# A change to a kernel

A Trainium2 kernel in raw Bass for eight cores. Each change is traced through the code before it is run; then its result is given, and at the end why.

## The inputs

From the reference program:

~~~python
kernel_name = 'mk_dlrm_tower_d1_rec_r8_d5b4e5'
~~~

The reference program's inputs, by name, type and shape, before any split over the cores:

~~~text
dense_ctx: float32 [2048, 16]
ids: int32 [2048, 32]
tbl_0: float32 [1000, 32]
tbl_1: float32 [1000, 32]
tbl_2: float32 [1000, 32]
tbl_3: float32 [125000, 32]
tbl_4: float32 [1000, 32]
tbl_5: float32 [125000, 32]
tbl_6: float32 [1000, 32]
tbl_7: float32 [12500, 32]
tbl_8: float32 [1000, 32]
tbl_9: float32 [125000, 32]
tbl_10: float32 [12500, 32]
tbl_11: float32 [12500, 32]
tbl_12: float32 [125000, 32]
tbl_13: float32 [1000, 32]
tbl_14: float32 [12500, 32]
tbl_15: float32 [125000, 32]
tbl_16: float32 [125000, 32]
tbl_17: float32 [12500, 32]
tbl_18: float32 [1250, 32]
tbl_19: float32 [125000, 32]
tbl_20: float32 [1250, 32]
tbl_21: float32 [12500, 32]
tbl_22: float32 [12500, 32]
tbl_23: float32 [1000, 32]
tbl_24: float32 [1250, 32]
tbl_25: float32 [1250, 32]
tbl_26: float32 [1000, 32]
tbl_27: float32 [1250, 32]
tbl_28: float32 [1000, 32]
tbl_29: float32 [1000, 32]
tbl_30: float32 [1250, 32]
tbl_31: float32 [1000, 32]
W_top1: float32 [145, 512]
b_top1: float32 [512]
W_top2: float32 [512, 256]
b_top2: float32 [256]
W_top3: float32 [256, 1]
L0_rec_W0: float32 [128, 1024]
L0_rec_b0: float32 [128]
L0_rec_W1: float32 [128, 2048]
L0_rec_b1: float32 [128]
L0_rec_W2: float32 [1, 2048]
L0_rec_b2: float32 [1]
~~~

## The kernel

This version passes the check below. Parts that the changes do not touch are left out, as marked.

~~~python
import numpy as np
import concourse.bass as bass
from concourse import mybir
from contextlib import ExitStack
F32 = mybir.dt.float32
F32R = mybir.dt.float32r
I32 = mybir.dt.int32
ALU = mybir.AluOpType
ACT = mybir.ActivationFunctionType
AX = mybir.AxisListType
CORES = 8
B, F, D = 2048 // CORES, 32, 32
O = 128
H = O // 2
DENSE, HID1, HID2 = 16, 512, 256
T = 512
SB = T // D
NQ = B // SB
QUAD = 4
NK = NQ // QUAD
REP = 128 // F
ROT_PAIRS = F // REP // 2
GATHERS = SB * F // 128
SHIFT_S, SHIFT_HALF = 4, F // 2
SHIFT0 = [t % 4 + SHIFT_HALF * (t // 4) for t in range(2 * ROT_PAIRS)]
ROT = 2 * ROT_PAIRS
W0_TILES, W1_TILES, W2_TILES = 4, 16, QUAD
W1_SPLIT = W1_TILES // 2 + 2
AHEAD = 2
STREAM = [("L1", 0, 0), ("L1", 0, 1), ("L1", 1, 0), ("L1", 1, 1), ("L0", 0, 0), ("L1", 2, 0), ("L1", 2, 1), ("L0", 1, 0),
          ("L1", 3, 0), ("L1", 3, 1)]
def forms_of(entry):
    kind, u, half = entry
    return "split" if kind == "L1" and half == 1 and u >= 1 else "whole"
P_RING, PART_RING = 8, 4
X_RING, XG_RING, XQ_RING, XREP_RING, DIRECT_RING = 3, 4, 3, 2, 3
LOW_BACK = 2
AT_Z0, AT_Z1 = 3, 6
AT_H1LO, AT_DIRECT = 7, 7
AT_V = 7
AT_X_MAIN = 9
Z2_PRODUCT, Z2_SUM, Z2_OUT = (1, 3), (1, 5), (1, 6)
WARM_UP = 10
TOP_LOAD_STEP = 2
XS_AT = {0: [3], 1: [6], 3: [8], 4: [9], 5: [10, 11], 6: [12], 7: [13], 8: [14], 9: [15]}
XS_LATE = {0: [4, 5], 1: [7]}
XQ_AT = {1: [0, 1, 2, 3, 4, 5], 2: [6, 7], 4: [8], 5: [9], 6: [10, 11], 7: [12], 8: [13], 9: [14], 10: [15]}
def gather_after(q, g):
    if q < QUAD:
        return None if q < 3 else 1 + g // 2
    n = (q - QUAD) * GATHERS + g
    return 2 + 7 * n // 8 if q < 2 * QUAD else 20 + 2 * (n - QUAD * GATHERS)
TO_HID1, TO_HID2, TO_Y = [(13, 9), (14, 1), (14, 2), (14, 3)], (15, 3), (15, 5)
HID1_OUT, HID2_OUT, Y_OUT = {(14, 3): (0, 1), (14, 7): (2, 3)}, (15, 6), (15, 7)
MLP_BLOCKS = [(0, 3 * QUAD * SB), (3 * QUAD * SB, B)]
LAST_B = MLP_BLOCKS[-1][1] - MLP_BLOCKS[-1][0]
class Slot:
    def __init__(self, entry, step, at):
        (self.kind, self.u, self.half), maker = entry
        self.split = maker == "split"
        self.step, self.at = step, at
        self.q = step + AHEAD if self.kind == "L0" else step
def all_slots():
    layer0, layer1 = ([k for k in STREAM if k[0] == kind] for kind in ("L0", "L1"))
    slots = [Slot((e, forms_of(e)), step, i) for step in range(-AHEAD, 0) for i, e in enumerate(layer0)]
    for q in range(NQ):
        stream = STREAM if q + AHEAD < NQ else layer1
        slots += [Slot((e, forms_of(e)), q, at) for at, e in enumerate(stream)]
    part = 0
    for n, x in enumerate(slots):
        x.n = n + 1
        part += x.split
        x.part = part
    return slots
SLOTS = all_slots()
STEPS = {q: [x for x in SLOTS if x.step == q] for q in range(-AHEAD, NQ)}
PARTS = [x for x in SLOTS if x.split]
FIRST_L1 = next(x.n for x in SLOTS if x.kind == "L1")
def slot_of(kind, q, u, half=0):
    return next(x for x in SLOTS if (x.kind, x.q, x.u, x.half) == (kind, q, u, half))
def last_of(kind, q):
    return [x for x in SLOTS if (x.kind, x.q) == (kind, q)][-1]
def windows(xs, q, first, rows):
    return bass.AP(tensor=xs.tensor, offset=xs.offset + (2 * F * q + first) * T,
                   ap=[[T, F], [SHIFT_S * T, REP], [1, rows * T]])
def scratch_rows(xs, q, n):
    return bass.AP(tensor=xs.tensor, offset=xs.offset + 2 * F * q * T + GATHERS * D * n,
                   ap=[[T, F], [F * T, 2], [1, GATHERS * D]])
def px_unit(q):
    return q if q < QUAD else QUAD - 1 + q // QUAD
def last_chunk(unit):
    return unit if unit < QUAD else QUAD * (unit - QUAD + 2) - 1
PX_AT = {(0, 6): 2, (1, 6): 3, **{(QUAD * k - AHEAD, 8): QUAD - 1 + k for k in range(1, NK)}}
def build(nc, table, ids, dense_ctx, w0_d, w0x_d, w1_d, w2_d, bias_d, ones_d,
          W_top1, b_top1, W_top2, b_top2, W_top3, out):
    ctx = ExitStack()
    with ctx:
        def sb(name, shape, dt=F32):
            return ctx.enter_context(nc.sbuf_tensor(name, shape, dt))
        def ps(name, shape):
            return ctx.enter_context(nc.psum_tensor(name, shape, F32))
        def sem(name):
            return ctx.enter_context(nc.semaphore(name))
        xs = nc.dram_tensor("x_scratch", (NQ, 2 * F, T), F32).ap()
        ids_t = sb("ids_t", [128, NQ * GATHERS + 1], I32)
        idx, base = ids_t[:, 0:NQ * GATHERS], ids_t[:, NQ * GATHERS:NQ * GATHERS + 1]
        XG = sb("XG", [128, XG_RING, GATHERS * D])
        XQ, XQrot = sb("XQ", [128, XQ_RING, T]), sb("XQrot", [128, T])
        xrep = sb("xrep", [128, XREP_RING, T])
        xrot = sb("xrot", [128, X_RING, ROT, T])
        hT_rows = sb("hT_rows", [128, T])
        hT = hT_rows[0:H, :]
        hrep = sb("hrep", [128, 2, 2, T])
        P = sb("P", [128, P_RING, 2, T])
        Phi, Plo = sb("Phi", [128, PART_RING, 2, T], F32R), sb("Plo", [128, PART_RING, 2, T], F32R)
        PX = sb("PX", [128, T])
# ... lines 117 to 121 left out
        ones = sb("ones", [128, QUAD])
        z2m = sb("z2m", [128, NK, QUAD, SB // REP, REP])
        feat = sb("feat", [128, B])
        w0x = sb("w0x", [128, 2, 4, 128])
        w0x_sum, w0x_low = sb("w0x_sum", [128, 4, 128]), sb("w0x_low", [128, 2, 128])
        W0xhi, W0xmix = sb("W0xhi", [128, 4, 128], F32R), sb("W0xmix", [128, 2, 128], F32R)
        W0f, W1f = sb("W0f", [128, W0_TILES, 128]), sb("W1f", [128, W1_TILES, 128])
# ... lines 129 to 131 left out
        bias = sb("bias", [128, 3])
# ... lines 133 to 139 left out
        ones_row, y_last = sb("ones_row", [1, LAST_B]), sb("y_last", [LAST_B, 1])
        bt2_row, wt3_row = (w0x[0:n, r, 0:2, :].rearrange("p q n -> p (q n)") for r, n in ((0, 1), (1, LAST_B)))
        y, hid2_last = xrep[0:1, 0, 0:MLP_BLOCKS[0][1]], xrep[0:LAST_B, 1, 0:HID2]
        w0a, w0b = (hid1[:, 2 * n:2 * n + 2, :].rearrange("p k n -> p (k n)").rearrange("p (t n) -> p t n", n=128)
                    for n in range(2))
        w2 = hid2[:, :, :].rearrange("p k n -> p (k n)").rearrange("p (t n) -> p t n", n=128)
        pz0, pz1, pV = ps("pz0", [128, 2, T]), ps("pz1", [128, 2, T]), ps("pV", [128, 2, T])
        pM = ps("pM", [128, 2, T])
        idx_loaded, idx_ready = sem("idx_loaded"), sem("idx_ready")
        w0_loaded, w0x_loaded, w2_loaded, bias_loaded = (sem("w0_loaded"), sem("w0x_loaded"), sem("w2_loaded"),
                                                         sem("bias_loaded"))
        top_loaded, w1f_loaded = sem("top_loaded"), sem("w1f_loaded")
        w2f_loaded = sem("w2f_loaded")
        w0_sum, w_hi, w_low_rows, w_lo, z2m_zero = (sem("w0_sum"), sem("w_hi"), sem("w_low_rows"), sem("w_lo"),
                                                    sem("z2m_zero"))
        xg_gathered = [sem(f"xg_gathered{r}") for r in range(XG_RING)]
        xs_written = [sem(f"xs_written{r}") for r in range(XG_RING)]
        xq_loaded = [sem(f"xq_loaded{r}") for r in range(XQ_RING)]
        xqrot_loaded = sem("xqrot_loaded")
        xrep_loaded = [sem(f"xrep_loaded{r}") for r in range(XREP_RING)]
        early_loaded = [sem(f"early_loaded{r}") for r in range(X_RING)]
        across_loaded = [sem(f"across_loaded{q}") for q in range(AHEAD)]
        late_loaded = [sem(f"late_loaded{r}") for r in range(X_RING)]
        h_made = sem("h_made")
        h_loaded = [sem(f"h_loaded{r}") for r in range(2)]
        made = sem("made")
        hi_ready, lo_ready, main_done = sem("hi_ready"), sem("lo_ready"), sem("main_done")
        px_made, pxhi_ready, pxlo_ready = sem("px_made"), sem("pxhi_ready"), sem("pxlo_ready")
# ... lines 168 to 175 left out
        TOP_LOADS = 10
        def gathered(q):
            return xg_gathered[q % XG_RING], 16 * GATHERS * (q // XG_RING + 1)
        def written(q):
            return xs_written[q % XG_RING], 16 * REP * (q // XG_RING + 1)
        def write_scratch(engine, q, parts):
            engine.wait_ge(*gathered(q))
            for n in parts:
                engine.dma_start(scratch_rows(xs, q, n), XG[F * n:F * n + F, q % XG_RING, :].unsqueeze(1)
                                 .broadcast_to([F, 2, GATHERS * D])).then_inc(xs_written[q % XG_RING], 16)
        def turn(q, ring):
            return 16 * (q // ring + 1)
        def hid1_psum(blk, m):
            first, end = MLP_BLOCKS[blk]
            n = end - first
            if blk == 0:
                return pM[:, m // 2, n * (m % 2):n * (m % 2) + n]
            return pM[:, m, 0:n] if m < 2 else pz0[:, m % 2, 0:n]
        block = ctx.enter_context(nc.Block())
        @block.sync
        def _(sp):
            def load_xrep(q):
                if q >= XREP_RING:
                    sp.wait_ge(made, last_of("L0", q - XREP_RING).n)
                    if q - XREP_RING < QUAD:
                        sp.wait_ge(px_made, q - XREP_RING + 1)
                sp.wait_ge(*written(q))
                sp.dma_start(xrep[:, q % XREP_RING, :], xs[q, 0:F, :].unsqueeze(1).broadcast_to([F, REP, T])
                             ).then_inc(xrep_loaded[q % XREP_RING], 16)
            def load_early(q):
                if q >= X_RING:
                    sp.wait_ge(made, slot_of("L1", q - X_RING, 1, 1).n)
                sp.wait_ge(*written(q))
                sp.dma_start(xrot[:, q % X_RING, 0:ROT // 2, :].rearrange("p r t -> p (r t)"),
                             windows(xs, q, SHIFT0[0], ROT // 2)).then_inc(early_loaded[q % X_RING], 16)
            def load_across(q):
                sp.wait_ge(*written(q))
                sp.dma_start(xrot[:, q % X_RING, ROT // 2, :], windows(xs, q, SHIFT0[ROT // 2], 1)).then_inc(across_loaded[q], 16)
            def load_late(q):
                if q >= X_RING:
                    sp.wait_ge(made, last_of("L1", q - X_RING).n)
                    if q - X_RING < QUAD:
                        sp.wait_ge(px_made, q - X_RING + 1)
                sp.wait_ge(*written(q))
                first = ROT // 2 + (q < AHEAD)
                sp.dma_start(xrot[:, q % X_RING, first:ROT, :].rearrange("p r t -> p (r t)"),
                             windows(xs, q, SHIFT0[first], ROT - first)).then_inc(late_loaded[q % X_RING], 16)
            def load_xq(q):
                k, c = divmod(q, QUAD)
                rows = slice(F * c, F * c + F)
                if k >= XQ_RING:
                    sp.wait_ge(q_done, k - XQ_RING + 1)
                sp.wait_ge(*written(q))
                sp.dma_start(XQ[rows, k % XQ_RING, :], xs[q, 0:F, :]).then_inc(xq_loaded[k % XQ_RING], 16)
                if k >= 1:
                    if k >= 2:
                        sp.wait_ge(px_made, QUAD + k - 1)
                    sp.dma_start(XQrot[rows, :], xs[q, F // 2:F // 2 + F, :]).then_inc(xqrot_loaded, 16)
            def load_top(n):
                to, of = [(wt1[:, :], W_top1[0:128, :]),
                          (wtz[:, :], W_top1[128:129, :].broadcast_to([128, HID1])),
                          (wtd, W_top1[129:129 + DENSE, :]),
                          (denseT, dense_ctx),
                          (wt2[:, :, :], W_top2.rearrange("(k p) n -> p k n", p=128)),
                          (wt3[:, :, :], W_top3.rearrange("(k p) n -> p k n", p=128)),
                          (bt1[:, :], b_top1.rearrange("(m p) -> p m", p=128)),
                          (bt2[:, :], b_top2.rearrange("(m p) -> p m", p=128)),
                          (bt2_row, b_top2.rearrange("(o n) -> o n", o=1)),
                          (wt3_row, W_top3.rearrange("n o -> o n").broadcast_to([LAST_B, HID2]))][n]
                sp.dma_start(to, of, allow_slow_non_contiguous=True).then_inc(top_loaded, 16)
            sp.dma_start(ids_t[:, :], ids).then_inc(idx_loaded, 16)
            write_scratch(sp, 0, range(REP // 2))
            for q in range(AHEAD):
                load_xrep(q)
                load_early(q)
                load_across(q)
            load_late(0)
            write_scratch(sp, 2, range(REP))
            load_late(1)
            load_xrep(2)
            load_early(2)
            load_late(2)
            for q in range(NQ):
                for c in XS_AT.get(q, []):
                    write_scratch(sp, c, range(REP))
                for c in XQ_AT.get(q, []):
                    load_xq(c)
                if q + X_RING < NQ:
# ... lines 264 to 269 left out
                if 0 <= q - TOP_LOAD_STEP < TOP_LOADS:
                    load_top(q - TOP_LOAD_STEP)
            sp.wait_ge(y_copied, 1)
            sp.dma_start(out[0:MLP_BLOCKS[0][1], :].rearrange("n o -> o n"), y).then_inc(stored, 16)
            sp.wait_ge(y_ready, 1)
            sp.dma_start(out[MLP_BLOCKS[1][0]:B, :], y_last[:, :]).then_inc(stored, 16)
            sp.wait_ge(stored, 16 * len(MLP_BLOCKS))
        @block.gpsimd
        def _(pool):
            def gather(q, g):
                if q >= XG_RING and g == 0:
                    pool.wait_ge(*written(q - XG_RING))
                after = gather_after(q, g)
                if after is not None:
                    pool.wait_ge(made, after)
                n = q * GATHERS + g
                nc.gpsimd.indirect_dma_start(XG[:, q % XG_RING, D * g:D * g + D], None, table,
                                             bass.IndirectOffsetOnAxis(ap=idx[:, n:n + 1], axis=0)
                                             ).then_inc(xg_gathered[q % XG_RING], 16)
            pool.wait_ge(idx_ready, 1)
            for q in range(NQ):
                for g in range(GATHERS):
                    gather(q, g)
        @block.vector
        def _(dve):
            def product(x):
                ring = x.n - 1
                if ring >= P_RING:
                    before = SLOTS[ring - P_RING]
                    if before.split:
                        dve.wait_ge(lo_ready, before.part)
                    else:
                        dve.wait_ge(main_done, before.n)
                pair = xrot[:, x.q % X_RING, 2 * x.u:2 * x.u + 2, :]
                if 2 * x.u < ROT // 2:
                    dve.wait_ge(early_loaded[x.q % X_RING], turn(x.q, X_RING))
                else:
                    dve.wait_ge(late_loaded[x.q % X_RING], turn(x.q, X_RING))
                    if x.q < AHEAD:
                        dve.wait_ge(across_loaded[x.q], 16)
                if x.kind == "L1":
                    dve.wait_ge(h_loaded[x.q % 2], 32 * (x.q // 2 + 1))
                    other = hrep[:, x.q % 2, x.half, :]
                else:
                    dve.wait_ge(xrep_loaded[x.q % XREP_RING], turn(x.q, XREP_RING))
                    other = xrep[:, x.q % XREP_RING, :]
                nc.vector.tensor_tensor(P[:, ring % P_RING, :, :], pair,
                                        other.unsqueeze(1).broadcast_to([128, 2, T]), ALU.mult).then_inc(made, 1)
            def low_part(x):
                if not x.split:
                    return
                dve.wait_ge(hi_ready, x.part)
                whole = P[:, (x.n - 1) % P_RING, :, :]
                r = (x.part - 1) % PART_RING
                nc.vector.tensor_tensor(Plo[:, r, :, :], whole, Phi[:, r, :, :].bitcast(F32),
                                        ALU.subtract).then_inc(lo_ready, 1)
            def px_product(unit):
                if unit >= 1:
                    dve.wait_ge(pxlo_ready, unit)
                if unit < QUAD:
                    if unit < AHEAD:
                        dve.wait_ge(across_loaded[unit], 16)
                    else:
                        dve.wait_ge(late_loaded[unit % X_RING], turn(unit, X_RING))
                    dve.wait_ge(xrep_loaded[unit % XREP_RING], turn(unit, XREP_RING))
                    one, other = xrep[:, unit % XREP_RING, :], xrot[:, unit % X_RING, ROT // 2, :]
                else:
                    k = unit - QUAD + 1
                    dve.wait_ge(xqrot_loaded, 16 * QUAD * k)
                    dve.wait_ge(xq_loaded[k % XQ_RING], QUAD * turn(k, XQ_RING))
                    one, other = XQ[:, k % XQ_RING, :], XQrot[:, :]
                nc.vector.tensor_tensor(PX[:, :], one, other, ALU.mult).then_inc(px_made, 1)
            def px_low(unit):
                dve.wait_ge(pxhi_ready, unit + 1)
                nc.vector.tensor_tensor(PXlo[:, unit % 2, :], PX[:, :], PXhi[:, unit % 2, :].bitcast(F32),
                                        ALU.subtract).then_inc(pxlo_ready, 1)
            def h1_low(q):
                dve.wait_ge(h1_ready, q + 1)
                nc.vector.tensor_tensor(h1[H:128, :], h1f, h1[0:H, :].bitcast(F32),
                                        ALU.subtract).then_inc(h1lo_ready, 1)
            def direct_sum(q):
                dve.wait_ge(z0_read, q + 1)
                dve.wait_ge(z1_read, q + 1)
                nc.vector.tensor_reduce(feat[:, SB * q:SB * q + SB],
                                        direct[:, q % DIRECT_RING, :].rearrange("p (b d) -> p b d", d=D),
                                        AX.X, ALU.add).then_inc(direct_used, 1)
            def z2_product(k):
                if k >= 1:
                    dve.wait_ge(z2_sum, k)
                dve.wait_ge(v_done, QUAD * (k + 1))
                dve.wait_ge(xq_loaded[k % XQ_RING], QUAD * turn(k, XQ_RING))
                nc.vector.tensor_tensor(Qp[:, :], pV[:, k % 2, :], XQ[:, k % XQ_RING, :], ALU.mult).then_inc(q_done, 1)
            dve.wait_ge(idx_loaded, 16)
            nc.vector.tensor_tensor(idx, idx, base.broadcast_to([128, NQ * GATHERS]), ALU.add).then_inc(idx_ready, 1)
            dve.wait_ge(w0_loaded, 16)
            nc.vector.tensor_tensor(W0f[:, :, :], w0a, w0b, ALU.add).then_inc(w0_sum, 1)
            dve.wait_ge(w0x_loaded, 16)
            nc.vector.tensor_tensor(w0x_sum[:, :, :], w0x[:, 0, :, :], w0x[:, 1, :, :], ALU.add).then_inc(w0_sum, 1)
            nc.vector.memset(ones_row[:, :], 1.0)
            nc.vector.memset(z2m[:, :, :, :, :], 0.0).then_inc(z2m_zero, 1)
            dve.wait_ge(w_hi, 1)
            nc.vector.tensor_tensor(w0x_low[:, :, :], w0x_sum[:, 0:2, :], W0xhi[:, 0:2, :].bitcast(F32),
                                    ALU.subtract).then_inc(w_low_rows, 1)
            dve.wait_ge(w_low_rows, 1)
            nc.vector.tensor_tensor(W0xmix[:, :, :], w0x_low[:, :, :], W0xhi[:, 2:4, :].bitcast(F32),
                                    ALU.add).then_inc(w_lo, 1)
            for step in range(-AHEAD, 0):
                for x in STEPS[step]:
                    product(x)
                px_product(step + AHEAD)
                px_low(step + AHEAD)
            dve.wait_ge(w_hi, 2)
            dve.wait_ge(w1f_loaded, 16)
            nc.vector.tensor_tensor(W1lo[:, :, :], W1f[:, W1_SPLIT:W1_TILES, :], W1hi[:, :, :].bitcast(F32),
                                    ALU.subtract).then_inc(w_lo, 1)
            dve.wait_ge(w_hi, 3)
            dve.wait_ge(w2_loaded, 16)
            nc.vector.tensor_tensor(W2lo[:, :, :], w2, W2hi[:, :, :].bitcast(F32), ALU.subtract).then_inc(w_lo, 1)
            order = [x for q in range(NQ) for x in STEPS[q]]
            behind = [None] * LOW_BACK + order
# ... lines 390 to 416 left out
        def _(act):
            def high_part(x):
                if not x.split:
                    return
                if x.part > PART_RING:
                    act.wait_ge(main_done, PARTS[x.part - 1 - PART_RING].n)
                act.wait_ge(made, x.n)
                whole = P[:, (x.n - 1) % P_RING, :, :]
                nc.scalar.copy(Phi[:, (x.part - 1) % PART_RING, :, :], whole).then_inc(hi_ready, 1)
            def px_high(unit):
                act.wait_ge(px_made, unit + 1)
                if unit >= 2:
                    act.wait_ge(z0_done, last_chunk(unit - 2) + 1)
                nc.scalar.copy(PXhi[:, unit % 2, :], PX[:, :]).then_inc(pxhi_ready, 1)
            def z0_out(q):
                act.wait_ge(z0_done, q + 1)
                if q >= 1:
                    act.wait_ge(h_loaded[(q - 1) % 2], 32 * ((q + 1) // 2))
                nc.scalar.activation(hT, pz0[0:H, q % 2, :], ACT.Relu,
                                     bias=b0t[0:H, :]).then_inc(h_made, 1)
                if q >= DIRECT_RING:
                    act.wait_ge(direct_used, q - DIRECT_RING + 1)
                nc.scalar.activation(direct[0:H, q % DIRECT_RING, :], pz0[H:128, q % 2, :], ACT.Relu,
                                     bias=b0t[H:128, :]).then_inc(z0_read, 1)
            def spread_h(q):
                act.wait_ge(h_made, q + 1)
                if q >= 2:
                    act.wait_ge(made, last_of("L1", q - 2).n)
                for half in range(2):
                    act.dma_start(hrep[:, q % 2, half, :], hT[F * half:F * half + F, :].unsqueeze(1)
                                  .broadcast_to([F, REP, T])).then_inc(h_loaded[q % 2], 16)
            def z1_out(q):
                act.wait_ge(main_done, last_of("L1", q).n)
                z = pz1[:, q % 2, :]
                if q >= 1:
                    act.wait_ge(v_done, q)
                if q + 1 < NQ:
                    nc.scalar.activation(h1[0:H, :], z[0:H, :], ACT.Relu, bias=b1t[0:H, :])
                nc.scalar.activation(h1f, z[0:H, :], ACT.Relu, bias=b1t[0:H, :]).then_inc(h1_ready, 1)
                nc.scalar.activation(direct[H:128, q % DIRECT_RING, :], z[H:128, :], ACT.Relu,
                                     bias=b1t[H:128, :]).then_inc(z1_read, 1)
            def z2_out(k):
                act.wait_ge(z2_sum, k + 1)
                if k == 0:
                    act.wait_ge(z2m_zero, 1)
                for b in range(REP):
                    rows = slice(D * b, D * b + D)
                    sums = pV[rows, k % 2, 0:SB // REP * QUAD].rearrange("p (n c) -> p c n", c=QUAD)
                    nc.scalar.activation(z2m[rows, k, :, :, b], sums, ACT.Relu, bias=b2t[rows, :]).then_inc(z2_ready, 1)
            act.dma_start(hid1[:, :, :].rearrange("p k n -> p (k n)"), w0_d).then_inc(w0_loaded, 16)
            act.dma_start(w0x[:, :, :, :].rearrange("p k t n -> p (k t n)"), w0x_d).then_inc(w0x_loaded, 16)
            act.dma_start(bias[:, :], bias_d).then_inc(bias_loaded, 16)
            act.dma_start(W1f[:, :, :], w1_d).then_inc(w1f_loaded, 16)
            act.dma_start(w2, w2_d).then_inc(w2_loaded, 16)
            act.dma_start(W2f[:, :], w2_d[0:H, W2_TILES - 1, :]).then_inc(w2f_loaded, 16)
            act.dma_start(ones[:, :], ones_d).then_inc(ones_loaded, 16)
            act.wait_ge(w0_sum, 2)
            nc.scalar.copy(W0xhi[:, :, :], w0x_sum[:, :, :]).then_inc(w_hi, 1)
            write_scratch(act, 0, range(REP // 2, REP))
            write_scratch(act, 1, range(REP))
            act.wait_ge(w1f_loaded, 16)
            nc.scalar.copy(W1hi[:, :, :], W1f[:, W1_SPLIT:W1_TILES, :]).then_inc(w_hi, 1)
            act.wait_ge(w2_loaded, 16)
            nc.scalar.copy(W2hi[:, :, :], w2).then_inc(w_hi, 1)
            act.wait_ge(bias_loaded, 16)
            for q in range(AHEAD):
                px_high(q)
                z0_out(q)
                spread_h(q)
            def hid1_out(blk, parts=range(HID1 // 128)):
                first, end = MLP_BLOCKS[blk]
                for m in parts:
                    act.wait_ge(hid1_done, 4 * blk + (2 * (m // 2) + 2 if blk == 0 else m + 1))
                    nc.scalar.activation(hid1[:, m, first:end], hid1_psum(blk, m), ACT.Relu,
                                         bias=bt1[:, m:m + 1]).then_inc(hid1_act, 1)
            def hid2_out():
                first, end = MLP_BLOCKS[0]
                for m in range(HID2 // 128):
                    act.wait_ge(hid2_done, m + 1)
                    nc.scalar.activation(hid2[:, m, first:end], pM[:, m, 0:end - first], ACT.Relu,
                                         bias=bt2[:, m:m + 1]).then_inc(hid2_act, 1)
            def y_out():
                act.wait_ge(y_done, 1)
                nc.scalar.copy(y, pM[0:1, 0, 0:MLP_BLOCKS[0][1]]).then_inc(y_copied, 1)
            for q in range(NQ):
                for x in STEPS[q]:
                    high_part(x)
                    if (q, x.at) in PX_AT:
                        px_high(PX_AT[q, x.at])
                    if 1 <= q < NQ - 1 and x.at == AT_Z0:
                        z0_out(q + 1)
                        spread_h(q + 1)
                    if q >= 1 and x.at == AT_Z1:
                        z1_out(q - 1)
                    if q >= QUAD and (q % QUAD, x.at) == Z2_OUT:
                        z2_out(q // QUAD - 1)
# ... lines 513 to 523 left out
        def _(pe):
            def main(x):
                if x.kind == "L0":
                    acc, full_w = pz0[:, x.q % 2, :], W0f[:, 2 * x.u:2 * x.u + 2, :]
                    opens, closes = x.u == 0, False
                    if opens and x.q >= 2:
                        pe.wait_ge(z0_read, x.q - 1)
                else:
                    first = W1_TILES // 2 * x.half + 2 * x.u
                    acc, full_w = pz1[:, x.q % 2, :], W1f[:, first:first + 2, :]
                    split = slice(first - W1_SPLIT, first - W1_SPLIT + 2)
                    opens, closes = (x.u, x.half) == (0, 0), x is last_of("L1", x.q)
                    if opens and x.q >= 2:
                        pe.wait_ge(z1_read, x.q - 1)
                    if x.n == FIRST_L1:
                        pe.wait_ge(w1f_loaded, 16)
                if x.split:
                    r = (x.part - 1) % PART_RING
                    if x.part == 1:
                        pe.wait_ge(w_lo, 2)
                    hi_w, lo_w = W1hi[:, split, :], W1lo[:, split, :]
                    pe.wait_ge(hi_ready, x.part)
                    for t in range(2):
                        nc.tensor.matmul(acc, lo_w[:, t, :], Phi[:, r, t, :], start=opens and t == 0, stop=False)
                        nc.tensor.matmul(acc, hi_w[:, t, :], Phi[:, r, t, :], start=False, stop=False)
                    pe.wait_ge(lo_ready, x.part)
                    for t in range(2):
                        last = nc.tensor.matmul(acc, hi_w[:, t, :], Plo[:, r, t, :], start=False,
                                                stop=closes and t == 1)
                else:
                    pe.wait_ge(made, x.n)
                    for t in range(2):
                        last = nc.tensor.matmul(acc, full_w[:, t, :], P[:, (x.n - 1) % P_RING, t, :],
                                                start=opens and t == 0, stop=closes and t == 1)
                last.then_inc(main_done, 1)
            def x_main(q):
                pe.wait_ge(pxlo_ready, px_unit(q) + 1)
                acc, r = pz0[:, q % 2, :], px_unit(q) % 2
                rows, n = (slice(0, 128), 0) if q < QUAD else (slice(F * (q % QUAD), F * (q % QUAD) + F), 1)
                nc.tensor.matmul(acc, W0xmix[rows, n, :], PXhi[rows, r, :], start=False, stop=False)
                nc.tensor.matmul(acc, W0xhi[rows, n, :], PXlo[rows, r, :], start=False, stop=True).then_inc(z0_done, 1)
# ... lines 565 to 577 left out
            def layer2_sum(k):
                if k == 0:
                    pe.wait_ge(ones_loaded, 16)
                pe.wait_ge(q_done, k + 1)
                for n in range(SB // REP):
                    last = nc.tensor.matmul(pV[:, k % 2, QUAD * n:QUAD * n + QUAD], Qp[:, 128 * n:128 * n + 128],
                                            ones[:, :], start=True, stop=True)
                last.then_inc(z2_sum, 1)
# ... lines 586 to 589 left out
                def dense(m):
                    nc.tensor.matmul(hid1_psum(blk, m), wtd[:, 128 * m:128 * m + 128], denseT[:, first:end],
                                     start=True, stop=False)
                def features(m):
                    nc.tensor.matmul(hid1_psum(blk, m), wt1[:, 128 * m:128 * m + 128], feat[:, first:end],
                                     start=False, stop=False)
                def layer2_sums(m):
                    nc.tensor.matmul(hid1_psum(blk, m), wtz[:, 128 * m:128 * m + 128], z2,
                                     start=False, stop=True).then_inc(hid1_done, 1)
# ... lines 599 to 622 left out
            def to_hid2():
                first, end = MLP_BLOCKS[0]
                for k in range(HID1 // 128):
                    pe.wait_ge(hid1_act, 4)
                    for m in range(HID2 // 128):
                        last = nc.tensor.matmul(pM[:, m, 0:end - first], wt2[:, k, 128 * m:128 * m + 128],
                                                hid1[:, k, first:end], start=k == 0, stop=k == 3)
                        if k == 3:
                            last.then_inc(hid2_done, 1)
            def to_y():
                first, end = MLP_BLOCKS[0]
                pe.wait_ge(hid2_act, 2)
                for k in range(HID2 // 128):
                    last = nc.tensor.matmul(pM[0:1, 0, 0:end - first], wt3[:, k, :], hid2[:, k, first:end],
                                            start=k == 0, stop=k == 1)
                last.then_inc(y_done, 1)
            def last_to_hid2():
                first, end = MLP_BLOCKS[1]
                sums = pz1[0:end - first, 0, 0:HID2]
                for k in range(HID1 // 128):
                    pe.wait_ge(hid1_act, 4 + k + 1)
                    last = nc.tensor.matmul(sums, hid1[:, k, first:end], wt2[:, k, :], start=False, stop=k == 3)
                last.then_inc(hid2_done, 1)
            pe.wait_ge(w0_sum, 1)
            for n in range(WARM_UP):
                nc.tensor.matmul(pz1[:, 0, :], W0f[:, 0, :], W0f[:, :, :].rearrange("p t n -> p (t n)"),
                                 start=True, stop=True)
            for step in range(-AHEAD, 0):
                for x in STEPS[step]:
                    main(x)
                if step == -AHEAD:
                    pe.wait_ge(w_lo, 1)
                x_main(step + AHEAD)
            for q in range(NQ):
                for x in STEPS[q]:
                    main(x)
                    if q + AHEAD < NQ and x.at == AT_X_MAIN:
                        x_main(q + AHEAD)
                    if q >= 1 and x.at == AT_V:
                        if q == 1:
                            pe.wait_ge(w_lo, 3)
                        layer2(q - 1)
                    if q >= QUAD and (q % QUAD, x.at) == Z2_SUM:
                        layer2_sum(q // QUAD - 1)
# ... lines 667 to 674 left out
def rotations():
    i, s = np.divmod(np.arange(128), REP)
    return (i[:, None] + np.array(SHIFT0)[None, :] + SHIFT_S * s[:, None]) % F
def laid_out(inputs):
# ... lines 679 to 687 left out
    w0x = np.zeros((2, 4, 128, O), W0.dtype)
    for term, rows in enumerate((pair[:F // 2], pair[F // 2:])):
        for half in range(2):
            w0x[term, 2 * half, 128 // 2 * half:128 // 2 * (half + 1):REP] = rows
            for c in range(QUAD):
                w0x[term, 2 * half + 1, F * c + F // 2 * half:F * c + F // 2 * (half + 1)] = rows
    w1 = np.concatenate([W1[:, i + F * half, m].transpose(1, 2, 0) for half in range(2)], axis=1)
    w2 = np.zeros((128, W2_TILES, 128), W2.dtype)
    for c in range(QUAD):
        w2[:, c, F * c:F * c + F] = np.concatenate([W2, W2])
    tables = [np.asarray(inputs[f"tbl_{n}"]) for n in range(F)]
    first_row = np.cumsum([0] + [t.shape[0] for t in tables[:-1]])
    shared = {"table": np.concatenate(tables), "w1": w1, "w2": w2,
              "w0": np.concatenate([w0a, w0b], axis=1).reshape(128, -1), "w0x": w0x.transpose(2, 0, 1, 3).reshape(128, -1),
              "ones": np.kron(np.eye(QUAD, dtype=np.float32), np.ones((F, 1), np.float32)),
              "bias": np.stack([np.broadcast_to(np.asarray(inputs["L0_rec_b" + n]), 128) for n in "012"], axis=1)}
    for name in ("W_top1", "b_top1", "W_top2", "b_top2", "W_top3"):
        shared[name] = np.asarray(inputs[name])
    shared = {name: np.ascontiguousarray(a) for name, a in shared.items()}
    ids = np.asarray(inputs["ids"]).reshape(CORES, B, F)
    ids = ids.reshape(CORES, NQ, REP, GATHERS, F).transpose(0, 2, 4, 1, 3).reshape(CORES, 128, -1)
    base = np.broadcast_to(np.tile(first_row, REP).astype(ids.dtype)[:, None], (CORES, 128, 1))
    ids = np.concatenate([ids, base], axis=2)
    dense = np.asarray(inputs["dense_ctx"]).reshape(CORES, B, DENSE).transpose(0, 2, 1)
    own = [{"ids": np.ascontiguousarray(ids[c]), "dense": np.ascontiguousarray(dense[c])} for c in range(CORES)]
    return shared, own
def kernel(**inputs):
    import concourse.bacc as bacc
    from concourse.bass_utils import run_bass_kernel_spmd
    shared, own = laid_out(inputs)
    nc = bacc.Bacc("TRN2", target_bir_lowering=False, num_devices=CORES)
    d = {name: nc.dram_tensor("in_" + name, a.shape, mybir.dt.from_np(a.dtype), kind="ExternalInput").ap()
         for name, a in {**shared, **own[0]}.items()}
    out = nc.dram_tensor("y_out", (B, 1), F32, kind="ExternalOutput").ap()
    build(nc, d["table"], d["ids"], d["dense"], d["w0"], d["w0x"], d["w1"], d["w2"], d["bias"], d["ones"],
          d["W_top1"], d["b_top1"], d["W_top2"], d["b_top2"], d["W_top3"], out)
    maps = [{"in_" + name: a for name, a in {**shared, **mine}.items()} for mine in own]
    r = run_bass_kernel_spmd(nc, maps, core_ids=list(range(CORES)))
    return np.concatenate([core["y_out"] for core in r.results])
~~~

## The check

Each version is built for the chip and then run in the instruction-level simulator with its race detector on. The run must end, and the outputs must be finite and agree with the reference within bounds. A version can fail by a data race, a semaphore race, a deadlock, NaN or inf, wrong values, a read of memory that it has not written, or a refusal by the build. The simulator fills memory that was never written with NaN and refuses most reads of bytes that still belong to an earlier tile. The race detector takes semaphore waits and drains, with what follows from them, as order. Queue order serves between TensorE's matmuls and transposes, except in the row-tile case below; on another engine it does not order a compute instruction's write after an earlier compute instruction's read, whatever the distance. It also counts as data races, when nothing orders them, two engines on one PSUM bank and 32-partition quadrant, reads included; two matmuls from different row tiles of one tiling mode into one bank and quadrant; and two Pool instructions in which different Q7 cores both read or both write the same 16 partitions, the cores being counted from each operand's start partition. A wait on an engine's compute instruction covers its earlier compute instructions. Most reads of SBUF or PSUM bytes last written under another tensor's name are refused, padding included.

## Change 1, to the kernel above

~~~diff
--- before.py
+++ after.py
@@ -27,10 +27,13 @@
 W0_TILES, W1_TILES, W2_TILES = 4, 16, QUAD
 W1_SPLIT = W1_TILES // 2 + 2
 AHEAD = 2
-STREAM = [("L1", 0, 0), ("L1", 0, 1), ("L1", 1, 0), ("L1", 1, 1), ("L0", 0, 0), ("L1", 2, 0), ("L1", 2, 1), ("L0", 1, 0),
-          ("L1", 3, 0), ("L1", 3, 1)]
+PICKS = 2 + ROT // 2
+LAYER1 = [("L1", u, half, 0) for u in range(ROT_PAIRS) for half in range(2)]
+STREAM = LAYER1[0:4] + [("L0", 0, 0, 2)] + LAYER1[4:6] + [("L0", 1, 0, 2)] + LAYER1[6:8]
+FIRST_STREAM = (LAYER1[0:4] + [("L0", 0, 0, 1), ("L0", 1, 0, 1)] + LAYER1[4:6] + [("L0", 0, 0, 2)] + LAYER1[6:8]
+                + [("L0", 1, 0, 2)])
 def forms_of(entry):
-    kind, u, half = entry
+    kind, u, half, _ = entry
     return "split" if kind == "L1" and half == 1 and u >= 1 else "whole"
 P_RING, PART_RING = 8, 4
 X_RING, XG_RING, XQ_RING, XREP_RING, DIRECT_RING = 3, 4, 3, 2, 3
@@ -38,7 +41,8 @@
 AT_Z0, AT_Z1 = 3, 6
 AT_H1LO, AT_DIRECT = 7, 7
 AT_V = 7
-AT_X_MAIN = 9
+AT_X_MAIN = {**{(q, 9): q + AHEAD for q in range(1, NQ - AHEAD)}, (0, 6): 1, (0, 11): 2}
+AT_FIRST_Z0 = 7
 Z2_PRODUCT, Z2_SUM, Z2_OUT = (1, 3), (1, 5), (1, 6)
 WARM_UP = 10
 TOP_LOAD_STEP = 2
@@ -56,16 +60,15 @@
 LAST_B = MLP_BLOCKS[-1][1] - MLP_BLOCKS[-1][0]
 class Slot:
     def __init__(self, entry, step, at):
-        (self.kind, self.u, self.half), maker = entry
-        self.split = maker == "split"
+        self.kind, self.u, self.half, ahead = entry
+        self.split = forms_of(entry) == "split"
         self.step, self.at = step, at
-        self.q = step + AHEAD if self.kind == "L0" else step
+        self.q = step + ahead
 def all_slots():
-    layer0, layer1 = ([k for k in STREAM if k[0] == kind] for kind in ("L0", "L1"))
-    slots = [Slot((e, forms_of(e)), step, i) for step in range(-AHEAD, 0) for i, e in enumerate(layer0)]
+    slots = [Slot(e, -1, u) for u, e in enumerate([("L0", 0, 0, 1), ("L0", 1, 0, 1)])]
     for q in range(NQ):
-        stream = STREAM if q + AHEAD < NQ else layer1
-        slots += [Slot((e, forms_of(e)), q, at) for at, e in enumerate(stream)]
+        stream = FIRST_STREAM if q == 0 else STREAM if q + AHEAD < NQ else LAYER1
+        slots += [Slot(e, q, at) for at, e in enumerate(stream)]
     part = 0
     for n, x in enumerate(slots):
         x.n = n + 1
@@ -73,7 +76,7 @@
         x.part = part
     return slots
 SLOTS = all_slots()
-STEPS = {q: [x for x in SLOTS if x.step == q] for q in range(-AHEAD, NQ)}
+STEPS = {q: [x for x in SLOTS if x.step == q] for q in range(-1, NQ)}
 PARTS = [x for x in SLOTS if x.split]
 FIRST_L1 = next(x.n for x in SLOTS if x.kind == "L1")
 def slot_of(kind, q, u, half=0):
@@ -90,8 +93,8 @@
     return q if q < QUAD else QUAD - 1 + q // QUAD
 def last_chunk(unit):
     return unit if unit < QUAD else QUAD * (unit - QUAD + 2) - 1
-PX_AT = {(0, 6): 2, (1, 6): 3, **{(QUAD * k - AHEAD, 8): QUAD - 1 + k for k in range(1, NK)}}
-def build(nc, table, ids, dense_ctx, w0_d, w0x_d, w1_d, w2_d, bias_d, ones_d,
+PX_AT = {(0, 5): 1, (0, 10): 2, (1, 6): 3, **{(QUAD * k - AHEAD, 8): QUAD - 1 + k for k in range(1, NK)}}
+def build(nc, table, ids, dense_ctx, w0_d, w0x_d, w1_d, w2_d, bias_d, ones_d, pick_d,
           W_top1, b_top1, W_top2, b_top2, W_top3, out):
     ctx = ExitStack()
     with ctx:
@@ -143,13 +146,22 @@
         w0a, w0b = (hid1[:, 2 * n:2 * n + 2, :].rearrange("p k n -> p (k n)").rearrange("p (t n) -> p t n", n=128)
                     for n in range(2))
         w2 = hid2[:, :, :].rearrange("p k n -> p (k n)").rearrange("p (t n) -> p t n", n=128)
-        pz0, pz1, pV = ps("pz0", [128, 2, T]), ps("pz1", [128, 2, T]), ps("pV", [128, 2, T])
-        pM = ps("pM", [128, 2, T])
+        pick = P[:, P_RING - 1, :, :].rearrange("p t n -> p (t n)").rearrange("p (k n) -> p k n", n=128)
+        first_banks, last_banks = ps("first_banks", [128, 4, T]), ps("last_banks", [128, 4, T])
+        pz1, pV = first_banks[:, 0:2, :], first_banks[:, 2:4, :]
+        pz0, pM = last_banks[:, 0:2, :], last_banks[:, 2:4, :]
+        def picked(k):
+            banks, k = (first_banks, k) if k < QUAD else (last_banks, k - QUAD)
+            return banks[:, :, GATHERS * D * k:GATHERS * D * k + GATHERS * D]
+        def by_blocks(a):
+            return a.rearrange("p (n c) -> p n c", n=REP)
         idx_loaded, idx_ready = sem("idx_loaded"), sem("idx_ready")
         w0_loaded, w0x_loaded, w2_loaded, bias_loaded = (sem("w0_loaded"), sem("w0x_loaded"), sem("w2_loaded"),
                                                          sem("bias_loaded"))
         top_loaded, w1f_loaded = sem("top_loaded"), sem("w1f_loaded")
-        w2f_loaded = sem("w2f_loaded")
+        w2f_loaded, pick_loaded = sem("w2f_loaded"), sem("pick_loaded")
+        pick_done, copied_a, copied_v, h_spread = (sem("pick_done"), sem("copied_a"), sem("copied_v"),
+                                                   sem("h_spread"))
         w0_sum, w_hi, w_low_rows, w_lo, z2m_zero = (sem("w0_sum"), sem("w_hi"), sem("w_low_rows"), sem("w_lo"),
                                                     sem("z2m_zero"))
         xg_gathered = [sem(f"xg_gathered{r}") for r in range(XG_RING)]
@@ -158,7 +170,7 @@
         xqrot_loaded = sem("xqrot_loaded")
         xrep_loaded = [sem(f"xrep_loaded{r}") for r in range(XREP_RING)]
         early_loaded = [sem(f"early_loaded{r}") for r in range(X_RING)]
-        across_loaded = [sem(f"across_loaded{q}") for q in range(AHEAD)]
+        across_loaded = {q: sem(f"across_loaded{q}") for q in (1, 2)}
         late_loaded = [sem(f"late_loaded{r}") for r in range(X_RING)]
         h_made = sem("h_made")
         h_loaded = [sem(f"h_loaded{r}") for r in range(2)]
@@ -185,6 +197,8 @@
                                  .broadcast_to([F, 2, GATHERS * D])).then_inc(xs_written[q % XG_RING], 16)
         def turn(q, ring):
             return 16 * (q // ring + 1)
+        def turn_past_first(q, ring):
+            return 16 * ((q + ring - 1) // ring)
         def hid1_psum(blk, m):
             first, end = MLP_BLOCKS[blk]
             n = end - first
@@ -217,7 +231,7 @@
                     if q - X_RING < QUAD:
                         sp.wait_ge(px_made, q - X_RING + 1)
                 sp.wait_ge(*written(q))
-                first = ROT // 2 + (q < AHEAD)
+                first = ROT // 2 + (q < X_RING)
                 sp.dma_start(xrot[:, q % X_RING, first:ROT, :].rearrange("p r t -> p (r t)"),
                              windows(xs, q, SHIFT0[first], ROT - first)).then_inc(late_loaded[q % X_RING], 16)
             def load_xq(q):
@@ -244,16 +258,18 @@
                           (wt3_row, W_top3.rearrange("n o -> o n").broadcast_to([LAST_B, HID2]))][n]
                 sp.dma_start(to, of, allow_slow_non_contiguous=True).then_inc(top_loaded, 16)
             sp.dma_start(ids_t[:, :], ids).then_inc(idx_loaded, 16)
-            write_scratch(sp, 0, range(REP // 2))
-            for q in range(AHEAD):
-                load_xrep(q)
-                load_early(q)
-                load_across(q)
+            sp.dma_start(P[:, P_RING - 1, :, :].rearrange("p t n -> p (t n)"), pick_d).then_inc(pick_loaded, 16)
+            write_scratch(sp, 0, range(REP))
             load_late(0)
+            write_scratch(sp, 1, range(REP))
+            load_xrep(1)
+            load_early(1)
+            load_across(1)
             write_scratch(sp, 2, range(REP))
             load_late(1)
             load_xrep(2)
             load_early(2)
+            load_across(2)
             load_late(2)
             for q in range(NQ):
                 for c in XS_AT.get(q, []):
@@ -277,6 +293,8 @@
         @block.gpsimd
         def _(pool):
             def gather(q, g):
+                if q == XG_RING and g == 0:
+                    pool.wait_ge(pick_done, PICKS)
                 if q >= XG_RING and g == 0:
                     pool.wait_ge(*written(q - XG_RING))
                 after = gather_after(q, g)
@@ -301,17 +319,26 @@
                     else:
                         dve.wait_ge(main_done, before.n)
                 pair = xrot[:, x.q % X_RING, 2 * x.u:2 * x.u + 2, :]
-                if 2 * x.u < ROT // 2:
-                    dve.wait_ge(early_loaded[x.q % X_RING], turn(x.q, X_RING))
+                if 2 * x.u >= ROT // 2:
+                    dve.wait_ge(late_loaded[x.q % X_RING], turn(x.q, X_RING))
+                    if x.q in across_loaded:
+                        dve.wait_ge(across_loaded[x.q], 16)
+                elif x.q == 0:
+                    dve.wait_ge(copied_a, 3 + x.u)
+                    dve.wait_ge(copied_v, 2)
                 else:
-                    dve.wait_ge(late_loaded[x.q % X_RING], turn(x.q, X_RING))
-                    if x.q < AHEAD:
-                        dve.wait_ge(across_loaded[x.q], 16)
-                if x.kind == "L1":
-                    dve.wait_ge(h_loaded[x.q % 2], 32 * (x.q // 2 + 1))
+                    dve.wait_ge(early_loaded[x.q % X_RING], turn_past_first(x.q, X_RING))
+                if x.kind == "L1" and x.q == 0:
+                    dve.wait_ge(h_spread, x.half + 1)
+                    other = pV[:, x.half, :]
+                elif x.kind == "L1":
+                    dve.wait_ge(h_loaded[x.q % 2], 2 * turn_past_first(x.q, 2))
                     other = hrep[:, x.q % 2, x.half, :]
                 else:
-                    dve.wait_ge(xrep_loaded[x.q % XREP_RING], turn(x.q, XREP_RING))
+                    if x.q == 0:
+                        dve.wait_ge(copied_a, 1)
+                    else:
+                        dve.wait_ge(xrep_loaded[x.q % XREP_RING], turn_past_first(x.q, XREP_RING))
                     other = xrep[:, x.q % XREP_RING, :]
                 nc.vector.tensor_tensor(P[:, ring % P_RING, :, :], pair,
                                         other.unsqueeze(1).broadcast_to([128, 2, T]), ALU.mult).then_inc(made, 1)
@@ -327,12 +354,17 @@
                 if unit >= 1:
                     dve.wait_ge(pxlo_ready, unit)
                 if unit < QUAD:
-                    if unit < AHEAD:
-                        dve.wait_ge(across_loaded[unit], 16)
+                    if unit == 0:
+                        dve.wait_ge(copied_a, 1)
+                        dve.wait_ge(copied_v, 2)
                     else:
-                        dve.wait_ge(late_loaded[unit % X_RING], turn(unit, X_RING))
-                    dve.wait_ge(xrep_loaded[unit % XREP_RING], turn(unit, XREP_RING))
-                    one, other = xrep[:, unit % XREP_RING, :], xrot[:, unit % X_RING, ROT // 2, :]
+                        if unit in across_loaded:
+                            dve.wait_ge(across_loaded[unit], 16)
+                        else:
+                            dve.wait_ge(late_loaded[unit % X_RING], turn(unit, X_RING))
+                        dve.wait_ge(xrep_loaded[unit % XREP_RING], turn_past_first(unit, XREP_RING))
+                    one = xrep[:, unit % XREP_RING, :]
+                    other = xrot[:, unit % X_RING, ROT // 2, :]
                 else:
                     k = unit - QUAD + 1
                     dve.wait_ge(xqrot_loaded, 16 * QUAD * k)
@@ -373,11 +405,13 @@
             dve.wait_ge(w_low_rows, 1)
             nc.vector.tensor_tensor(W0xmix[:, :, :], w0x_low[:, :, :], W0xhi[:, 2:4, :].bitcast(F32),
                                     ALU.add).then_inc(w_lo, 1)
-            for step in range(-AHEAD, 0):
-                for x in STEPS[step]:
-                    product(x)
-                px_product(step + AHEAD)
-                px_low(step + AHEAD)
+            for k in range(QUAD, PICKS):
+                dve.wait_ge(pick_done, PICKS)
+                nc.vector.tensor_copy(by_blocks(xrot[:, 0, k - 1, :]), picked(k)).then_inc(copied_v, 1)
+            for x in STEPS[-1]:
+                product(x)
+            px_product(0)
+            px_low(0)
             dve.wait_ge(w_hi, 2)
             dve.wait_ge(w1f_loaded, 16)
             nc.vector.tensor_tensor(W1lo[:, :, :], W1f[:, W1_SPLIT:W1_TILES, :], W1hi[:, :, :].bitcast(F32),
@@ -430,8 +464,10 @@
                 nc.scalar.copy(PXhi[:, unit % 2, :], PX[:, :]).then_inc(pxhi_ready, 1)
             def z0_out(q):
                 act.wait_ge(z0_done, q + 1)
-                if q >= 1:
-                    act.wait_ge(h_loaded[(q - 1) % 2], 32 * ((q + 1) // 2))
+                if q == 1:
+                    act.wait_ge(h_spread, 2)
+                elif q >= 2:
+                    act.wait_ge(h_loaded[(q - 1) % 2], 2 * turn_past_first(q - 1, 2))
                 nc.scalar.activation(hT, pz0[0:H, q % 2, :], ACT.Relu,
                                      bias=b0t[0:H, :]).then_inc(h_made, 1)
                 if q >= DIRECT_RING:
@@ -472,17 +508,17 @@
             act.dma_start(ones[:, :], ones_d).then_inc(ones_loaded, 16)
             act.wait_ge(w0_sum, 2)
             nc.scalar.copy(W0xhi[:, :, :], w0x_sum[:, :, :]).then_inc(w_hi, 1)
-            write_scratch(act, 0, range(REP // 2, REP))
-            write_scratch(act, 1, range(REP))
+            for k in range(QUAD):
+                act.wait_ge(pick_done, QUAD)
+                to = xrep[:, 0, :] if k == 0 else xrot[:, 0, k - 1, :]
+                nc.scalar.copy(by_blocks(to), picked(k)).then_inc(copied_a, 1)
             act.wait_ge(w1f_loaded, 16)
             nc.scalar.copy(W1hi[:, :, :], W1f[:, W1_SPLIT:W1_TILES, :]).then_inc(w_hi, 1)
+            px_high(0)
+            act.wait_ge(bias_loaded, 16)
+            z0_out(0)
             act.wait_ge(w2_loaded, 16)
             nc.scalar.copy(W2hi[:, :, :], w2).then_inc(w_hi, 1)
-            act.wait_ge(bias_loaded, 16)
-            for q in range(AHEAD):
-                px_high(q)
-                z0_out(q)
-                spread_h(q)
             def hid1_out(blk, parts=range(HID1 // 128)):
                 first, end = MLP_BLOCKS[blk]
                 for m in parts:
@@ -503,7 +539,7 @@
                     high_part(x)
                     if (q, x.at) in PX_AT:
                         px_high(PX_AT[q, x.at])
-                    if 1 <= q < NQ - 1 and x.at == AT_Z0:
+                    if q < NQ - 1 and x.at == (AT_Z0 if q else AT_FIRST_Z0):
                         z0_out(q + 1)
                         spread_h(q + 1)
                     if q >= 1 and x.at == AT_Z1:
@@ -645,19 +681,28 @@
                 last.then_inc(hid2_done, 1)
             pe.wait_ge(w0_sum, 1)
             for n in range(WARM_UP):
-                nc.tensor.matmul(pz1[:, 0, :], W0f[:, 0, :], W0f[:, :, :].rearrange("p t n -> p (t n)"),
+                nc.tensor.matmul(pz0[:, 1, :], W0f[:, 0, :], W0f[:, :, :].rearrange("p t n -> p (t n)"),
                                  start=True, stop=True)
-            for step in range(-AHEAD, 0):
-                for x in STEPS[step]:
-                    main(x)
-                if step == -AHEAD:
-                    pe.wait_ge(w_lo, 1)
-                x_main(step + AHEAD)
+            pe.wait_ge(pick_loaded, 16)
+            pe.wait_ge(*gathered(0))
+            for k in range(PICKS):
+                for n in range(REP):
+                    rows = slice(F * n, F * n + F)
+                    last = nc.tensor.matmul(picked(k)[:, n, :], pick[rows, k, :], XG[rows, 0, :], start=True, stop=True)
+                last.then_inc(pick_done, 1)
+            pe.wait_ge(copied_v, 2)
+            for x in STEPS[-1]:
+                main(x)
+            pe.wait_ge(w_lo, 1)
+            x_main(0)
+            pe.wait_ge(h_made, 1)
+            for half in range(2):
+                nc.tensor.matmul(pV[:, half, :], pick[0:H, PICKS + half, :], hT, start=True, stop=True).then_inc(h_spread, 1)
             for q in range(NQ):
                 for x in STEPS[q]:
                     main(x)
-                    if q + AHEAD < NQ and x.at == AT_X_MAIN:
-                        x_main(q + AHEAD)
+                    if (q, x.at) in AT_X_MAIN:
+                        x_main(AT_X_MAIN[q, x.at])
                     if q >= 1 and x.at == AT_V:
                         if q == 1:
                             pe.wait_ge(w_lo, 3)
@@ -692,6 +737,13 @@
             for c in range(QUAD):
                 w0x[term, 2 * half + 1, F * c + F // 2 * half:F * c + F // 2 * (half + 1)] = rows
     w1 = np.concatenate([W1[:, i + F * half, m].transpose(1, 2, 0) for half in range(2)], axis=1)
+    pick = np.zeros((128, PICKS + 2, 128), np.float32)
+    for k in range(PICKS):
+        of = np.arange(128) // REP if k == 0 else m[:, k - 1]
+        for n in range(REP):
+            pick[F * n + of, k, np.arange(128)] = 1
+    for half in range(2):
+        pick[F * half + np.arange(128) // REP, PICKS + half, np.arange(128)] = 1
     w2 = np.zeros((128, W2_TILES, 128), W2.dtype)
     for c in range(QUAD):
         w2[:, c, F * c:F * c + F] = np.concatenate([W2, W2])
@@ -699,7 +751,7 @@
     first_row = np.cumsum([0] + [t.shape[0] for t in tables[:-1]])
     shared = {"table": np.concatenate(tables), "w1": w1, "w2": w2,
               "w0": np.concatenate([w0a, w0b], axis=1).reshape(128, -1), "w0x": w0x.transpose(2, 0, 1, 3).reshape(128, -1),
-              "ones": np.kron(np.eye(QUAD, dtype=np.float32), np.ones((F, 1), np.float32)),
+              "pick": pick.reshape(128, -1), "ones": np.kron(np.eye(QUAD, dtype=np.float32), np.ones((F, 1), np.float32)),
               "bias": np.stack([np.broadcast_to(np.asarray(inputs["L0_rec_b" + n]), 128) for n in "012"], axis=1)}
     for name in ("W_top1", "b_top1", "W_top2", "b_top2", "W_top3"):
         shared[name] = np.asarray(inputs[name])
@@ -719,7 +771,7 @@
     d = {name: nc.dram_tensor("in_" + name, a.shape, mybir.dt.from_np(a.dtype), kind="ExternalInput").ap()
          for name, a in {**shared, **own[0]}.items()}
     out = nc.dram_tensor("y_out", (B, 1), F32, kind="ExternalOutput").ap()
-    build(nc, d["table"], d["ids"], d["dense"], d["w0"], d["w0x"], d["w1"], d["w2"], d["bias"], d["ones"],
+    build(nc, d["table"], d["ids"], d["dense"], d["w0"], d["w0x"], d["w1"], d["w2"], d["bias"], d["ones"], d["pick"],
           d["W_top1"], d["b_top1"], d["W_top2"], d["b_top2"], d["W_top3"], out)
     maps = [{"in_" + name: a for name, a in {**shared, **mine}.items()} for mine in own]
     r = run_bass_kernel_spmd(nc, maps, core_ids=list(range(CORES)))
~~~

### Trace

1. Hunks in order.
 - Constants: `PICKS = 2 + ROT // 2`; `STREAM` entries carry an `ahead`; `FIRST_STREAM` is added; `AT_X_MAIN` becomes a dict.
 - `Slot`/`all_slots`: only two slots before step 0. `PX_AT` gains (0,5) and (0,10).
 - `build`: `pick` is a view of P slot 7; PSUM becomes `first_banks` and `last_banks`, four banks each; new semaphores `pick_loaded`, `pick_done`, `copied_a`, `copied_v`, `h_spread`; `across_loaded` for 1 and 2.
 - SP: loads pick, writes scratch 0 and 1 itself, drops xrep, early and across loads of chunk 0.
 - Pool: a wait on `pick_done` before gather 4.
 - DVE: new waits in `product` and `px_product`; two PSUM copies into xrot.
 - ACT: four PSUM copies, `z0_out(0)` without `spread_h(0)`.
 - PE: warm-up moves to pz0 bank 1; pick matmuls; h spread by matmul into pV.
 - Host: the pick array.

2. Numbers. SB=16, NQ=16, GATHERS=4, REP=4, ROT=8, PICKS=6. Slots: n=1,2 are L0 of chunk 0. Step 0 has twelve, n=at+3: L1 at 0-3, L0 q1 at 4,5, L1 u2 at 6,7, L0 q2 u0 at 8, L1 u3 at 9,10, L0 q2 u1 at 11. Step 0 ends at n=14, as before (4+10), so the absolute `made` counts of `gather_after` keep their places from step 1 on. Gather 3 needs made 1 or 2, and those need only chunk 0.

3. PICKS+2=8 blocks of 128 make 1024 columns, exactly P slot 7 (2×512). First overwriter of slot 7: ring=7, n=8. Has PE finished with pick? The last reads of pick are the two h-spread matmuls. DVE passed `dve.wait_ge(h_spread, x.half + 1)` with value 2 at n=4, before n=8. The read is ordered, and the bytes are P's by name.

4. Pick matmuls: lhsT `pick[rows, k, :]` is [32,128], moving `XG[rows, 0, :]` is [32,128], output `picked(k)[:, n, :]` lies in bank n. Row tile n always writes bank n of its half, so two row tiles never share a bank. k=0..3 fill columns 0..511 of first_banks; k=4,5 fill 0..255 of last_banks. Each start clears bits only, as the Trainium skill's PSUM page says, so earlier columns keep their data. XG is covered by `pe.wait_ge(*gathered(0))`, pick by `pick_loaded`.

5. Does the warm-up collide? It writes last_banks bank 1 with all 128 rows, then row tile 1 writes columns of that bank at k=4,5. These differ in tiling mode, not row tiles of one mode, and both are on the TensorE queue, where the skill's TensorE page has matmuls start and complete in program order. The checker's row-tile clause names one tiling mode, so queue order is taken to serve here; some doubt stays.

6. Bank conflicts during the copies. ACT reads first_banks after pick_done≥4, when PE writes only last_banks. DVE reads last_banks after pick_done≥6. PE next writes pz0 bank 0 after `pe.wait_ge(copied_v, 2)`. Could PE write pV or pz1 while ACT still copies? `main` for n=2 waits made 2, and DVE's product n=2 (u=1) waited `copied_a, 3 + x.u` = 4. All four ACT copies are therefore ordered before h spread and L1. This closes transitively.

7. Values. Scratch column 128n+c of feature f is XG[32n+f, c]. `by_blocks` gives xrep[p,128n+c] from bank n, feature p//4; row k-1 takes `m[:, k-1]`. Rows 0,1,2 come from ACT (counts 2,3,4), rows 3,4 from DVE. u=0 needs rows 0,1: copied_a≥3. u=1 needs 2,3: copied_a≥4 and copied_v≥2. Row 4 is for `px_product(0)` and u=2; copied_v was waited. Rows 5-7 come from `load_late(0)`, first=5. `m` is defined in the left-out part of laid_out; the existing w1 line uses it as the row map.

8. Does DVE read its own copies stale? The skill's VectorE page warns that its DRAIN does not order a same-engine read after write; `dve.wait_ge(copied_v, 2)` stands before the first product.

9. Shifted counts. early_loaded ring 3: q=1,2,3 → 16, q=4 → 32; the loads per slot match, since slot 0 starts at q=3. xrep ring 2: q=1,2 → 16, q=3,4 → 32; slot 0 starts at 2. h_loaded: q=1,2 → 32, q=15 → 2·16·8=256, with slot 1 having eight chunks of two DMAs. late_loaded keeps `turn`, since load_late(0) remains. across q=1,2 matches `q < X_RING` in load_late once chunk 0's row 4 comes from DVE.

10. h spread. PE waits `h_made` 1, writes pV banks 2 and 3 of first_banks. lhsT is [64,128], moving hT [64,512], one bank each. DVE's product takes one PSUM input, the legal limit. Half 0 is read from bank 2 while PE may write bank 3; pz1 is banks 0,1. Next pV writer is layer2(0), at step 1 slot 7; PE has by then waited made of step 1 products, which come after all step 0 reads. layer2's body is partly left out, but its place suffices. hT's rewrite: `z0_out(1)` waits h_spread 2; `z0_out(2)` waits h_loaded[1] 32.

11. pz0 banks. L0 q1 goes to bank 1, L0 q2 to bank 0 after `z0_read` 1. x_main(1) follows at 6, x_main(2) at 11, after their L0 slots at 5 and 11. Steps 1..13 give chunks 3..15. Every chunk gets one closing matmul, in order.

12. Deadlock before step 0? DVE: w_hi 1 from W0xhi, then pick_done 6, products, px_product(0), px_low(0) on ACT's px_high(0). ACT reaches px_high(0) after W1hi, needing only w1f. PE then does x_main(0), giving z0_done 1, h_made and h spread. ACT makes W2hi (w_hi 3) after z0_out(0), and DVE waits for it only after px_low(0). No cycle. SP's load_xrep(2) waits made 2 and px_made 1, which need no SP load after the pick load.

13. Deadlock in step 0? ACT at 7 makes high part n=10, then z0_out(1), needing x_main(1), which follows PE's unsplit slot 6 and pxlo 2. ACT's px_high(1) is at 5. DVE's placing of px_low in the loop is left out; a delay of a slot or two needs only products with free ring places and part 1's hi_ready. n=11 needs main_done 3, no x_main. px_high(2) waits z0_done 1. SP's xrep 3 waits made 8 and px_made 2, both before slot 6. No cycle shows.

14. Reuse. XG slot 0: gather 4 waits pick_done 6 and written(0). xrot slot 0 rows 0-3: load_early(3) waits made 6; rows 4-7 wait made 13 and px_made 1. xrep slot 0: made 2 and px_made 1. `xs_written[0]` gets its four increments from SP alone, and chunk 4 cannot start before written(0) was met. XG slot 0's two readers are both covered.

15. Weighing. No fault was found. The riskiest new access is PE's pV write over banks ACT was copying; DVE's `dve.wait_ge(copied_a, 3 + x.u)` with made 2 closes it. Remaining doubt is the warm-up beside the row tiles, and the DVE loop that is left out. The forecast is that the check is met.

Verdict before the run: it passes the check (chance of passing: 82 in 100).

### Result

The version passed the check. It also gave the right result on a Trainium2 chip.

## Why change 1 passed

A near version failed with a data race:

~~~text
PsumBankConflict: PSUM bank conflict (core 0): DVE READ(last_banks) and the earlier PE WRITE(last_banks) both use PSUM bank 4, partitions 0-31, and nothing orders them: the earlier instruction is PE instruction #31 and engine DVE is only synchronized with PE instructions through #30.
Prior Instruction I-1989 :  PE Matmult out=[dt.float32@last_banks_set+128:[[2048, 128], [1, 128]]] in=[dt.float32@XG_set:[[512, 32], [1, 128]], dt.float32@P_set+7808:[[8192, 32], [1, 128]]] start_tensor_calc=True stop_tensor_calc=True tile_size=(32, 128) tile_position=(0, 0) 
[cut]
~~~

From that version to this one:

~~~diff
--- before.py
+++ after.py
@@ -407,5 +407,5 @@
                                     ALU.add).then_inc(w_lo, 1)
             for k in range(QUAD, PICKS):
-                dve.wait_ge(pick_done, k + 1)
+                dve.wait_ge(pick_done, PICKS)
                 nc.vector.tensor_copy(by_blocks(xrot[:, 0, k - 1, :]), picked(k)).then_inc(copied_v, 1)
             for x in STEPS[-1]:
~~~

The easiest place to break is the copying of the picked PSUM blocks while PE still fills the same banks. `picked(k)` takes 128 columns of all four banks of its tensor, so k=4 (columns 0 to 127) and k=5 (columns 128 to 255) share every bank of `last_banks`. The deciding rule, in the check's text and on the Trainium skill's PSUM page, is that two engines must be kept apart by bank and quadrant, not by address.

The near version waited `k + 1`, so DVE's copy of k=4 started at `pick_done` 5. Ten warm-ups and five picks of four matmuls make 30 PE instructions, which is the message's "through #30". Instruction #31 writes `last_banks_set+128` from `P_set+7808`, and 7×1024 + 5×128 = 7808, so it is k=5, n=0, in bank 4.

Here `dve.wait_ge(pick_done, PICKS)` waits for all six picks, and PE's `pe.wait_ge(copied_v, 2)` keeps its next write to those banks behind the copies. ACT's `act.wait_ge(pick_done, QUAD)` does the same for `first_banks`. PE's later write there follows `made` 2, whose product waited `copied_a` 4.

The trace in hindsight. The forecast was right. One slip does not touch the argument: step 10 calls `layer2`'s body partly left out, but none of it is printed. Step 6 decided it: it took DVE's reads to follow `pick_done` 6 and PE's next write to follow `copied_v`. The near version leaves the first of these open and keeps the second. Step 15 named the `pV` write as the riskiest access instead; step 6 had already closed both. Step 5 rested on a guess about the warm-up beside the row tiles; the simulator's pass settles that the checker reports nothing there, and the chip run gave the right result. Step 13 rested on DVE's left-out loop, including the place of `px_product(1)`; step 7 took `m` from the left-out part of `laid_out`. The pass settles that neither breaks the check.

To carry over. When PE fills several column blocks of the same PSUM banks and quadrants and another engine evacuates them block by block, check that each copy waits for the last matmul into those banks, not for its own block alone, unless PE waits for that copy before its next matmul into them.
